# A change to a kernel

A Trainium2 kernel in Tile for eight cores. Each change is traced through the code before it is run; then its result is given, and at the end why.

## The inputs

From the reference program:

~~~python
kernel_name = 'mk_conv_attn_hybrid_d2_conv_nchw128_f0d9c6'
~~~

The reference program's inputs, by name, type and shape, before any split over the cores:

~~~text
x: bfloat16 [4, 128, 64, 64]
L0_conv_Wq: bfloat16 [64, 128]
L0_conv_sq: bfloat16 [64]
L0_conv_bq: bfloat16 [64]
L0_conv_Wk: bfloat16 [64, 128]
L0_conv_sk: bfloat16 [64]
L0_conv_bk: bfloat16 [64]
L0_conv_Wvg: bfloat16 [256, 128]
L0_conv_svg: bfloat16 [256]
L0_conv_bvg: bfloat16 [256]
L0_conv_Wp: bfloat16 [128, 128]
L0_conv_sp: bfloat16 [128]
L0_conv_bp: bfloat16 [128]
L1_attn_W: bfloat16 [128, 128]
L1_attn_b: bfloat16 [128]
L1_ffn_W: bfloat16 [128, 128]
L1_ffn_V: bfloat16 [128, 128]
L1_ffn_gamma: bfloat16 [128]
L1_ffn_beta: bfloat16 [128]
~~~

## The kernel

This version passes the check below. Parts that the changes do not touch are left out, as marked.

~~~python
import contextlib
import ml_dtypes
import numpy as np
import concourse.bass as bass
import concourse.tile as tile
from concourse import mybir
from concourse.libnrt import (
    PhysicalAddress,
    get_dma_mask_from_physical,
    logical_to_physical_core_id,
)
F32 = mybir.dt.float32
BF = mybir.dt.bfloat16
AF = mybir.ActivationFunctionType
ALU = mybir.AluOpType
GROUPS = [list(range(8))]
P = 128
NARMS = 512
SHIFT_B = 64.0
WARM = 6
LCH = 4
SUM_LO = 1e-30
SUM_HI = 1e30
VV_MAX = 1.25
def input_shard_spec():
    return {}
def _target(arm, rank, limit=16):
    lg = arm.logical - arm.logical % 8 + rank
    phys = logical_to_physical_core_id(lg, arm.node_id_4, trn_type="TRN2")
    mask = get_dma_mask_from_physical(arm.pa.phys, phys)
    engines = [e for e in range(16) if mask >> e & 1][:limit]
    assert len(engines) == limit
    pa = PhysicalAddress.from_phys(phys, node_id=arm.node_id_4)
    return pa.pnc, pa.rid, sum(1 << e for e in engines)
def fallback(tc, x, out, *, wqT, wkT, wvgT, wpT, w1, w2, vT, rowt, qk4, ones_bf, mhalf, consts, ident_bf, identg, gam, bet):
    nc = tc.nc
    v, a, pe, gp = nc.vector, nc.scalar, nc.tensor, nc.gpsimd
    X = mybir.AxisListType.X
    ident = consts[:, 0:128]
    with contextlib.ExitStack() as st:
# ... lines 41 to 44 left out
        t2T = big.tile([P, 4, 4096], F32, name="f_t2T")
        x2T = big.tile([P, 4, 4096], BF, name="f_x2T")
        bst = big.tile([P, 128, 6], F32, name="f_bst")
        w2T = big.tile([P, P], BF, name="f_w2T")
        def psum(dt=F32):
            return pss.tile([P, 512 if dt == F32 else 1024], dt, name="fs", tag="fs")
        def rsqrt(dst, var, eps):
            v.tensor_scalar(out=dst, in0=var, scalar1=eps, scalar2=None, op0=ALU.add)
            gp.tensor_tensor(out=dst, in0=dst, in1=mhalf[:, 0:1], op=ALU.pow)
        def layer_norm(src, dst):
            s6 = wk_.tile([P, 6], F32, name="fs6")
            mv = wk_.tile([P, 2], F32, name="fmv")
            rs = wk_.tile([P, 1], F32, name="frs")
            v.bn_stats(out=s6[:], in_=src)
            v.bn_aggr(out=mv[:], in_=s6[:])
            rsqrt(rs[:], mv[:, 1:2], 1e-5)
            v.tensor_scalar(out=dst, in0=src, scalar1=mv[:, 0:1], scalar2=rs[:], op0=ALU.subtract, op1=ALU.mult)
        def transposed(src, dst):
            t = psum(BF)
            pe.transpose(out=t[:, 0:128], in_=src, identity=ident_bf[:])
            v.tensor_copy(out=dst, in_=t[:, 0:128])
        def attend(q, keys, vals):
            m8 = wk_.tile([P, 8], F32, name="fm8")
# ... lines 68 to 71 left out
            nm = wk_.tile([P, 1], F32, name="fnm")
            v.tensor_reduce(out=nm[:], in_=m8[:], axis=X, op=ALU.max)
            v.tensor_scalar(out=nm[:], in0=nm[:], scalar1=-1.0, scalar2=None, op0=ALU.mult)
            o = pso.tile([P, 512], F32, name="fo", tag="fo")
            for c in range(8):
                s = psum()
                pe.matmul(s[:], lhsT=q, rhs=keys[:, c * 512 : (c + 1) * 512], start=True, stop=True)
                p = wk_.tile([P, 512], BF, name="fp")
# ... lines 80 to 83 left out
                pT = wk_.tile([P, 512], BF, name="fpT")
# ... lines 85 to 90 left out
            oc = wk_.tile([P, 129], F32, name="foc")
            v.tensor_copy(out=oc[:], in_=o[:, 0:129])
            r = wk_.tile([P, 1], F32, name="fr")
# ... lines 94 to 96 left out
        with tc.sbuf_pool(name="fbat", bufs=1) as bat:
            xk = bat.tile([P, 4096], BF, name="f_x")
            xn = bat.tile([P, 4096], BF, name="f_xn")
            q2T = xn
            qf = bat.tile([P, 4096], BF, name="f_q")
            kf = bat.tile([P, 4096], BF, name="f_k")
            va = bat.tile([P, 32, 132], BF, name="f_v")
            ga = bat.tile([P, 32, P], BF, name="f_g")
            t1 = bat.tile([P, 32, P], F32, name="f_t1")
            xl = bat.tile([P, 32, 132], BF, name="f_xl")
            gst = bat.tile([P, 8, 6], F32, name="f_gst")
            gm = bat.tile([P, 8], F32, name="f_gm")
            v.memset(va[:], 1.0)
            v.memset(xl[:], 1.0)
            with tc.For_i(0, 4, 1) as b:
# ... lines 112 to 133 left out
                for t in range(32):
# ... lines 135 to 138 left out
                    tmp = wk_.tile([P, P], BF, name="ftmp")
                    a.activation(tmp[:], s[:, 128:256], AF.Tanh, scale=0.5)
                    v.tensor_scalar(out=ga[:, t, :], in0=tmp[:], scalar1=0.25, scalar2=0.25, op0=ALU.mult, op1=ALU.add)
                with tc.For_i(0, 32, 1) as qt:
                    oc, r = attend(qf[0:64, bass.ds(qt * 128, 128)], kf[0:64, :], va)
                    tm = wk_.tile([P, P], BF, name="ftm")
                    v.tensor_scalar(out=tm[:], in0=oc[:, 0:128], scalar1=r[:, 0:1], scalar2=1.0, op0=ALU.mult, op1=ALU.add)
                    v.tensor_tensor(out=tm[:], in0=tm[:], in1=ga[:, bass.ds(qt, 1), :].rearrange("p t c -> p (t c)"), op=ALU.mult)
                    gT = wk_.tile([P, P], BF, name="fgT")
# ... lines 148 to 152 left out
                    tt = wk_.tile([P, P], F32, name="ftt")
                    v.tensor_copy(out=tt[:], in_=y[:, 0:128])
                    v.tensor_copy(out=t1[:, bass.ds(qt, 1), :].rearrange("p t c -> p (t c)"), in_=tt[:])
                    xx = wk_.tile([P, P], BF, name="fxx")
                    layer_norm(tt[:], xx[:])
                    v.tensor_copy(out=xl[:, bass.ds(qt, 1), 0:128].rearrange("p t c -> p (t c)"), in_=xx[:])
                    xT = wk_.tile([P, P], BF, name="fxT")
# ... lines 160 to 163 left out
                with tc.For_i(0, 32, 1) as qt:
                    oc, r = attend(q2T[:, bass.ds(qt * 128, 128)], q2T, xl)
                    t2 = wk_.tile([P, P], F32, name="ft2")
# ... lines 167 to 170 left out
                    xx = wk_.tile([P, P], BF, name="fxx2")
                    layer_norm(t2[:], xx[:])
                    xT = wk_.tile([P, P], BF, name="fxT2")
# ... lines 174 to 182 left out
        with tc.sbuf_pool(name="fscan", bufs=1) as sc:
            ys = sc.tile([P, 4097, 4], BF, name="f_ys")
            bn = sc.tile([P, 6], F32, name="f_bn")
            dg = sc.tile([P, P], BF, name="f_dg")
            w2aT = sc.tile([P, P], BF, name="f_w2aT")
# ... lines 188 to 196 left out
            with tc.For_i(0, 4096, 64) as t0:
                wx = wk_.tile([P, 4, 64], BF, name="fwx")
                v.tensor_copy(out=wx[:], in_=x2T[:, :, bass.ds(t0, 64)])
                y = wk_.tile([P, 65, 4], BF, name="fy")
# ... lines 201 to 207 left out
            for b in range(4):
                for c in range(0, 4096, 1024):
                    ob = wk_.tile([P, 1024], BF, name="fob")
                    v.tensor_tensor(out=ob[:], in0=t2T[:, b, c : c + 1024], in1=ys[:, 1 + c : 1025 + c, b], op=ALU.add)
                    nc.sync.dma_start(out=out[b, :, :, :].rearrange("c h w -> c (h w)")[:, c : c + 1024], in_=ob[:])
def kernel(tc, ins, outs):
# ... lines 214 to 218 left out
    gp = nc.gpsimd
# ... lines 220 to 227 left out
    seldram = nc.inline_tensor(np.tile(sel_np.reshape(1, 72), (P, 1)), name="sel_tab")
    outer = contextlib.ExitStack()
    ctx = contextlib.ExitStack()
    with outer, ctx:
        keep = outer.enter_context(tc.sbuf_pool(name="keep", bufs=1))
        cst = ctx.enter_context(tc.sbuf_pool(name="cst", bufs=1))
        wrk = ctx.enter_context(tc.sbuf_pool(name="wrk", bufs=3))
# ... lines 235 to 237 left out
        ps_o = ctx.enter_context(tc.psum_pool(name="ps_o", bufs=1))
        pid = nc.partition_id()
        batch = pid // 2
        half = pid % 2
        xk = cst.tile([P, 4096], BF, name="xk")
        consts = keep.tile([P, 384], F32, name="consts")
        mhalf0 = cst.tile([P, 1], F32, name="mhalf0")
# ... lines 245 to 252 left out
        def load(name, src, shape, eng):
            t = (keep if name in ("w1", "w2", "gam", "bet") else cst).tile(shape, BF, name="in_" + name)
            eng.dma_start(out=t[:], in_=src)
            return t
        col = lambda ap: ap.rearrange("(p one) -> p one", one=1)
        row = lambda ap: ap.rearrange("(one p) -> one p", one=1)
        warm = cst.tile([P, 1], F32, name="warm")
        a.activation(warm[:], mhalf0[:], AF.Exp)
        ident_bf = keep.tile([P, P], BF, name="ident_bf")
        rowt = keep.tile([1, 1024], BF, name="rowt")
        def load_row(name, c0, eng):
            n = ins[name].shape[0]
            eng.dma_start(out=rowt[0:1, c0 : c0 + n], in_=row(ins[name]))
# ... lines 266 to 276 left out
        wp = load("wp", ins["L0_conv_Wp"][:, :], [P, P], nc.sync)
# ... lines 278 to 282 left out
        selt = cst.tile([P, 9], F32, name="selt")
        nc.sync.dma_start(out=selt[:], in_=seldram[:, bass.ds(pid * 9, 9)])
        odd = selt[:, 8:9]
        VS = 132
        KVW = 512 + 4 * VS
        ones_bf = keep.tile([P, P], BF, name="ones_bf")
        ones32 = cst.tile([P, P], F32, name="ones32")
        gp.memset(ones32[:], 1.0)
        mhalf = keep.tile([P, 4], F32, name="mhalf")
        wkT = keep.tile([P, 2, P], BF, name="wkT")
        va = cst.tile([P, 32, VS], BF, name="va")
        kv_own = [cst.tile([P, KVW], BF, name=f"kvown{g}") for g in range(4)]
        kv_oth = [cst.tile([P, KVW], BF, name=f"kvoth{g}") for g in range(4)]
        bshift = cst.tile([P, 1], F32, name="bshift")
        v.memset(mhalf[:], -0.5)
        v.memset(ones_bf[:], 1.0)
        v.memset(wkT[:], 0.0)
        gp.memset(va[:, :, 128:129], 1.0)
        gp.memset(bshift[:], -SHIFT_B)
        for g in range(4):
            gp.memset(kv_own[g][:, 512:].rearrange("p (t c) -> p t c", c=VS)[:, :, 128:VS], 1.0)
        def psum(name, dt=F32):
            return ps_s.tile([P, 1024 if dt == F32 else 2048], dt, name=name, tag="s")
        gst = cst.tile([P, 5, 6], F32, name="gst")
        gacc = cst.tile([P, 4], F32, name="gacc")
        junk = cst.tile([P, 1024], BF, name="junk")
        for i, cs in enumerate((slice(2048, 3072), slice(3584, 4096))):
            n = cs.stop - cs.start
            a.activation(junk[:, 0:n], xk[:, cs], AF.Copy, accum_out=gacc[:, 2 * i : 2 * i + 1])
            a.activation(junk[:, 0:n], xk[:, cs], AF.Square, accum_out=gacc[:, 2 * i + 1 : 2 * i + 2])
        for i, c in enumerate((0, 1, 2, 3, 6)):
            v.bn_stats(out=gst[:, i, :], in_=xk[:, c * 512 : (c + 1) * 512])
        gmv = cst.tile([P, 2], F32, name="gmv")
        v.bn_aggr(out=gmv[:], in_=gst[:].rearrange("p a b -> p (a b)"))
        v.scalar_tensor_tensor(out=gmv[:, 1:2], in0=gmv[:, 0:1], scalar=gmv[:, 0:1], in1=gmv[:, 1:2], op0=ALU.mult, op1=ALU.add)
        pg = psum("pg")
        pe.matmul(pg[:, 0:2], lhsT=consts[:, 256:384], rhs=gacc[:, 0:2], start=True, stop=False)
        pe.matmul(pg[:, 0:2], lhsT=consts[:, 128:256], rhs=gmv[:], start=False, stop=False)
        pe.matmul(pg[:, 0:2], lhsT=consts[:, 256:384], rhs=gacc[:, 2:4], start=False, stop=True)
        gm = cst.tile([P, 4], F32, name="gm")
        v.tensor_copy(out=gm[:, 0:2], in_=pg[:, 0:2])
        v.scalar_tensor_tensor(out=gm[:, 2:3], in0=gm[:, 0:1], scalar=gm[:, 0:1], in1=gm[:, 1:2], op0=ALU.mult, op1=ALU.subtract)
        v.tensor_scalar(out=gm[:, 2:3], in0=gm[:, 2:3], scalar1=-1.0, scalar2=1e-5, op0=ALU.mult, op1=ALU.add)
        gp.tensor_tensor(out=gm[:, 3:4], in0=gm[:, 2:3], in1=mhalf[:, 0:1], op=ALU.pow)
        xn = [cst.tile([P, 512], BF, name=f"xn{i}") for i in range(8)]
        def xnorm(i, eng=v):
            eng.tensor_scalar(
                out=xn[i][:], in0=xk[:, i * 512 : (i + 1) * 512],
                scalar1=gm[:, 0:1], scalar2=gm[:, 3:4], op0=ALU.subtract, op1=ALU.mult,
            )
        def xn_tile(t):
            return xn[t // 4][:, (t % 4) * 128 : (t % 4 + 1) * 128]
        qk4 = keep.tile([P, 4], F32, name="qk4")
        bbc = cst.tile([P, 768], F32, name="bbc")
        wqT = keep.tile([P, P], BF, name="wqT")
        wvgT = keep.tile([P, 256], BF, name="wvgT")
        wpT = keep.tile([P, P], BF, name="wpT")
        w2p = keep.tile([P, P], BF, name="w2p")
        w2T = cst.tile([P, P], BF, name="w2T")
        vT = keep.tile([P, P], BF, name="vT")
        pw = psum("pw", BF)
        pe.transpose(out=pw[:, 0:64], in_=wq[:], identity=ident_bf[0:64, 0:64])
        pe.transpose(out=pw[:, 64:128], in_=wk[:], identity=ident_bf[0:64, 0:64])
        for j in range(2):
            pe.transpose(out=pw[:, 128 * (j + 1) : 128 * (j + 2)], in_=wvg[:, j, :], identity=ident_bf[:])
        v.tensor_copy(out=wqT[:].rearrange("p (z c) -> p z c", z=2), in_=pw[:, 0:64].unsqueeze(1).to_broadcast([P, 2, 64]))
        v.tensor_copy(out=wkT[:].rearrange("p a (z c) -> p (a z) c", z=2)[:, 0:4:3, :], in_=pw[:, 64:128].unsqueeze(1).to_broadcast([P, 2, 64]))
        pb = psum("pb")
        for k in range(2):
            c1 = min(1024, 256 + 512 * (k + 1))
            pe.matmul(pb[:, 512 * k : 512 * k + c1 - 256 - 512 * k], lhsT=ones_bf[0:1, :], rhs=rowt[0:1, 256 + 512 * k : c1], start=True, stop=True)
        v.tensor_copy(out=bbc[:], in_=pb[:, 0:768])
        pc = psum("pc")
        for k in range(4):
            for r in (0, 64):
                pe.matmul(pc[r : r + 64, k : k + 1], lhsT=rowt[0:1, 64 * k : 64 * k + 64], rhs=ones_bf[0:1, 0:1], start=True, stop=True, skip_group_check=True)
        v.tensor_copy(out=qk4[:], in_=pc[:, 0:4])
        v.tensor_scalar(out=qk4[:, 0:3:2], in0=qk4[:, 0:3:2], scalar1=0.125, scalar2=None, op0=ALU.mult)
        v.tensor_tensor(out=wvgT[:], in0=pw[:, 128:384], in1=bbc[:, 256:512], op=ALU.mult)
        qd = [cst.tile([P, 512], BF, name=f"qd{g}") for g in range(4)]
        kp = [cst.tile([P, 512], BF, name=f"kp{i}") for i in range(4)]
        ga = cst.tile([P, 16, P], BF, name="ga")
        def qproj(g):
            t = psum(f"pq{g}")
            pe.matmul(t[:, 0:512], lhsT=wqT[:], rhs=xn[g][:], start=True, stop=True)
            v.tensor_scalar(out=qd[g][:], in0=t[:, 0:512], scalar1=qk4[:, 2:3], scalar2=qk4[:, 0:1], op0=ALU.mult, op1=ALU.add)
        def kproj(i):
            t = psum(f"pk{i}")
            pe.matmul(t[:, 0:512], lhsT=wkT[:, 0, :], rhs=xn[i][:], start=True, stop=False)
            pe.matmul(t[:, 0:512], lhsT=wkT[:, 1, :], rhs=xn[4 + i][:], start=False, stop=True)
            if i == 0:
                a.activation(kp[i][:], t[:, 0:512], AF.Identity, bias=qk4[:, 1:2], scale=qk4[:, 3:4])
            else:
                v.tensor_scalar(out=kp[i][:], in0=t[:, 0:512], scalar1=qk4[:, 3:4], scalar2=qk4[:, 1:2], op0=ALU.mult, op1=ALU.add)
        def proj8(name, tiles, w0, pe_bias=False):
            t = psum(name)
            if pe_bias:
                for k in range(2):
                    pe.matmul(
                        t[:, 512 * k : 512 * k + 512].rearrange("p (t c) -> p t c", c=128), lhsT=ones_bf[0:1, :],
                        rhs=rowt[0:1, 256 + w0 : 256 + w0 + 128].unsqueeze(1).to_broadcast([1, 4, 128]), start=True, stop=False, skip_group_check=True,
                    )
            for n, tt in enumerate(tiles):
                pe.matmul(t[:, n * 128 : (n + 1) * 128], lhsT=xn_tile(tt), rhs=wvgT[:, w0 : w0 + 128], start=(n % 4 == 0 and not pe_bias), stop=True, skip_group_check=True)
            if pe_bias:
                return t[:].rearrange("p (t c) -> p t c", c=128)
            h = wr2.tile([P, 8, P], F32, name="hvg")
            v.tensor_tensor(
                out=h[:], in0=t[:].rearrange("p (t c) -> p t c", c=128),
                in1=bbc[:, w0 : w0 + 128].unsqueeze(1).to_broadcast([P, 8, 128]), op=ALU.add,
            )
            return h[:]
        va4 = va[:].rearrange("p (z t) c -> p z t c", z=2)
        def vproj(i):
            h = proj8(f"pv{i}", [4 * i + n for n in range(4)] + [16 + 4 * i + n for n in range(4)], 0, i == 0)
            a.activation(va4[:, :, 4 * i : 4 * i + 4, 0:128], h.rearrange("p (z t) c -> p z t c", z=2), AF.Tanh, scale=0.5)
        def gproj(i):
            h = proj8(f"pg{i}", [8 * i + n for n in range(8)], 128)
            tmp = wr2.tile([P, 8, P], BF, name="gtmp")
            a.activation(tmp[:], h, AF.Tanh, scale=0.5)
            v.tensor_scalar(out=ga[:, 8 * i : 8 * i + 8, :], in0=tmp[:], scalar1=0.25, scalar2=0.25, op0=ALU.mult, op1=ALU.add)
        def late_weights():
            v.tensor_scalar(out=w2p[:], in0=w2[:], scalar1=w2[:, 127:128], scalar2=None, op0=ALU.subtract)
            t = psum("pw3", BF)
            pe.transpose(out=t[:, 0:128], in_=wp[:], identity=ident_bf[:])
            pe.transpose(out=t[:, 128:256], in_=w2p[:], identity=ident_bf[:])
            pe.transpose(out=t[:, 256:384], in_=vv[:], identity=ident_bf[:])
            v.tensor_tensor(out=wpT[:], in0=t[:, 0:128], in1=bbc[:, 640:768], op=ALU.mult)
            v.tensor_copy(out=w2T[:], in_=t[:, 128:256])
            v.tensor_copy(out=vT[:], in_=t[:, 256:384])
            t = psum("pvv")
            pe.matmul(t[:, 0:128], lhsT=vv[:], rhs=vv[:], start=True, stop=True)
            v.tensor_reduce(out=vflag[:], in_=t[:, 0:128], axis=mybir.AxisListType.X, op=ALU.add, apply_absolute_value=True)
            v.tensor_scalar(out=vflag[:], in0=vflag[:], scalar1=VV_MAX, scalar2=None, op0=ALU.is_gt)
            v.tensor_scalar(out=identg[:], in0=ident, scalar1=gam[:, 0:1], scalar2=None, op0=ALU.mult)
        bcol = cst.tile([P, P], BF, name="bcol")
        gp.memset(bcol[:], 0.0)
        identg = keep.tile([P, P], F32, name="identg")
        sums = cst.tile([P, 32], F32, name="sums")
        vflag = cst.tile([P, 1], F32, name="vflag")
        flag_mine = cst.tile([P, 2], F32, name="flag_mine")
        flag_all = cst.tile([P, 8, 2], F32, name="flag_all")
        SW = 9 + WARM // 2
        stat_mine = cst.tile([P, SW], F32, name="stat_mine")
        gp.memset(stat_mine[:], 0.0)
        stat_all = cst.tile([P, 8, SW], F32, name="stat_all")
        outg = [cst.tile([P, 8, 512], BF, name=f"outg{g}") for g in range(4)]
        t1 = cst.tile([P, 16, P], F32, name="t1")
        t2T = cst.tile([P, 2048], F32, name="t2T")
        x2T = cst.tile([P, 8 + 2048], BF, name="x2T")
        gp.memset(x2T[:], 1.0)
        bst = cst.tile([P, 6, 6], F32, name="bst")
        shared = [t[:] for t in kv_oth] + [stat_all[:], flag_all[:]] + [t[:] for t in outg]
        cc = ctx.enter_context(tc.collective(replica_groups=GROUPS, shared_outs=shared, sems=10))
        def rsqrt_ln(src4, st, mv, rs, eps):
            n = len(src4)
            for s in range(n):
                v.bn_stats(out=st[:, s, :], in_=src4[s])
            for s in range(n):
                v.bn_aggr(out=mv[:, s, :], in_=st[:, s, :])
            v.tensor_scalar(out=rs[:, 0:n], in0=mv[:, 0:n, 1], scalar1=eps, scalar2=None, op0=ALU.add)
            gp.tensor_tensor(out=rs[:, 0:n], in0=rs[:, 0:n], in1=mhalf[:, 0:n], op=ALU.pow)
        def layer_norm(src4, eps, dst4):
            st = wrk.tile([P, 4, 6], F32, name="lnst")
            mv = wrk.tile([P, 4, 2], F32, name="lnmv")
            rs = wrk.tile([P, 4], F32, name="lnrs")
            rsqrt_ln(src4, st, mv, rs, eps)
            for s in range(len(src4)):
                v.tensor_scalar(out=dst4[s], in0=src4[s], scalar1=mv[:, s, 0:1], scalar2=rs[:, s : s + 1], op0=ALU.subtract, op1=ALU.mult)
        def epi_a(g, o):
            oc = wrk.tile([P, 4, VS], F32, name="oc")
            for h in range(2):
                v.tensor_copy(out=oc[:, 2 * h : 2 * h + 2, 0:129], in_=o[h][:, 0 : 2 * VS].rearrange("p (t c) -> p t c", c=VS)[:, :, 0:129])
            gp.tensor_copy(out=sums[:, 4 * g : 4 * g + 4], in_=oc[:, :, 128])
            rs = wrk.tile([P, 4], F32, name="rsa")
            gt = wrk.tile([P, 4, P], BF, name="gated")
            tm = wrk.tile([P, 4, P], BF, name="tma")
            v.reciprocal(out=rs[:], in_=oc[:, :, 128])
            for s in range(4):
                v.tensor_scalar(out=tm[:, s, :], in0=oc[:, s, 0:128], scalar1=rs[:, s : s + 1], scalar2=1.0, op0=ALU.mult, op1=ALU.add)
            v.tensor_tensor(out=gt[:], in0=tm[:], in1=ga[:, g * 4 : g * 4 + 4, :], op=ALU.mult)
            yield
            yield
            tp = psum(f"tpa{g}", BF)
            for s in range(4):
                pe.transpose(out=tp[:, s * 128 : (s + 1) * 128], in_=gt[:, s, :], identity=ident_bf[:])
            gT = wrk.tile([P, 512], BF, name="gT")
            v.tensor_copy(out=gT[:], in_=tp[:, 0:512])
            yield
            y = psum(f"ya{g}")
            for s in range(4):
                tt = g * 4 + s
                os_ = y[:, s * 128 : (s + 1) * 128]
                pe.matmul(os_, lhsT=xk[:, tt * 128 : (tt + 1) * 128], rhs=ident_bf[:], start=(s == 0), stop=False, skip_group_check=True)
                pe.matmul(os_, lhsT=gT[:, s * 128 : (s + 1) * 128], rhs=wpT[:], start=False, stop=True, skip_group_check=True)
            v.tensor_tensor(
                out=t1[:, g * 4 : g * 4 + 4, :], in0=y[:, 0:512].rearrange("p (t c) -> p t c", c=128),
                in1=bbc[:, 512:640].unsqueeze(1).to_broadcast([P, 4, 128]), op=ALU.add,
            )
            kv = kv_own[g]
            vv_ = kv[:, 512:].rearrange("p (t c) -> p t c", c=VS)
            layer_norm([t1[:, g * 4 + s, :] for s in range(4)], 1e-5, [vv_[:, s, 0:128] for s in range(4)])
            yield
            yield
            yield
            tp = psum(f"tpb{g}", BF)
            for s in range(4):
                pe.transpose(out=tp[:, s * 128 : (s + 1) * 128], in_=vv_[:, s, 0:128], identity=ident_bf[:])
            xT = wrk.tile([P, 512], BF, name="xT")
            v.tensor_copy(out=xT[:], in_=tp[:, 0:512])
# ... lines 493 to 496 left out
            for arm in tc.SwitchCoreId([mybir.EngineType.Pool], n=NARMS):
                pnc, rid, mask = _target(arm, (arm.logical % 8) ^ 1)
                cc.remote_dma(kv_oth[g][:], kv[:], remote_sem=cc.sems[g], pid=pnc, routing_id=rid, dma_engine_mask=mask)
            cc.wait_inc(cc.sems[g], 16, acquire=[kv_oth[g][:]])
            yield
        def epi_b(g, o, subs, slot):
            n = len(subs)
            s0 = g * 4 + subs[0]
            c0 = s0 * 128
            oc = wrk.tile([P, 4, VS], F32, name="oc")
            for h in range(len(o)):
                m = n // len(o)
                v.tensor_copy(out=oc[:, m * h : m * h + m, 0:129], in_=o[h][:, 0 : m * VS].rearrange("p (t c) -> p t c", c=VS)[:, :, 0:129])
            gp.tensor_copy(out=sums[:, 16 + s0 : 16 + s0 + n], in_=oc[:, 0:n, 128])
            rs = wrk.tile([P, 4], F32, name="rsb")
            t2 = wrk.tile([P, 4, P], F32, name="t2")
            v.reciprocal(out=rs[:, 0:n], in_=oc[:, 0:n, 128])
            for s in range(n):
                v.scalar_tensor_tensor(out=t2[:, s, :], in0=oc[:, s, 0:128], scalar=rs[:, s : s + 1], in1=t1[:, s0 + s, :], op0=ALU.mult, op1=ALU.add)
            x2 = wrk.tile([P, 4, P], BF, name="x2")
            layer_norm([t2[:, s, :] for s in range(n)], 1e-5, [x2[:, s, :] for s in range(n)])
            yield
            yield
            tp = psum(f"tpc{s0}", BF)
            for s in range(n):
                pe.transpose(out=tp[:, s * 128 : (s + 1) * 128], in_=x2[:, s, :], identity=ident_bf[:])
            v.tensor_copy(out=x2T[0:127, WARM + c0 : WARM + c0 + n * 128], in_=tp[0:127, 0 : n * 128])
            yield
            wx = psum(f"wx{s0}")
            pe.matmul(wx[:, 0 : n * 128], lhsT=w2T[:], rhs=x2T[:, WARM + c0 : WARM + c0 + n * 128], start=True, stop=True)
            v.bn_stats(out=bst[:, slot, :] if slot < 6 else stat_mine[:, 3:9], in_=wx[:, 0 : n * 128])
            yield
            tq = psum(f"tpd{s0}")
            for s in range(n):
                pe.transpose(out=tq[:, s * 128 : (s + 1) * 128], in_=t2[:, s, :], identity=ident)
            v.tensor_copy(out=t2T[:, c0 : c0 + n * 128], in_=tq[:, 0 : n * 128])
            yield
        pend = []
        def advance(n=1):
            for _ in range(n):
                for it in list(pend):
                    try:
                        next(it)
                    except StopIteration:
                        pend.remove(it)
        def front_a(g, j):
            s = psum(f"sa{g}_{j}")
            for k in range(2):
                r = slice(64 * k, 64 * k + 64)
                pe.matmul(s[:, k * 512 : (k + 1) * 512], lhsT=kp[j // 4][r, (j % 4) * 128 : (j % 4 + 1) * 128], rhs=qd[g][r, :], start=True, stop=True)
            p = ptp.tile([P, 1024], BF, name="pa", tag="p")
            a.activation(p[:], s[:], AF.Exp)
            return p
        def kv_tile(i):
            src = (kv_own, kv_oth)[i // 4 % 2][i // 8]
            s = i % 4
            return src[:, s * 128 : (s + 1) * 128], src[:, 512 + s * VS : 512 + s * VS + 129]
        def front_b(g, j):
            s = psum(f"sb{g}_{j}")
            for k in range(2):
                pe.matmul(s[:, k * 512 : (k + 1) * 512], lhsT=kv_tile(2 * j + k)[0], rhs=kv_own[g][:, 0:512], start=True, stop=True)
            p = ptp.tile([P, 1024], BF, name="pb", tag="p")
            a.activation(p[:], s[:], AF.Exp, bias=bshift[:, 0:1])
            return p
        def new_o(nm):
            return [ps_o.tile([P, 512], F32, name=f"o{h}{nm}", tag=f"o{h}") for h in range(2)]
        def av(o, p, vt, first, last):
            for s in range(4):
                pe.matmul(
                    o[s // 2][:, (s % 2) * VS : (s % 2) * VS + 129], lhsT=p[:, s * 128 : (s + 1) * 128], rhs=vt,
                    start=(first and s % 2 == 0), stop=last, skip_group_check=True,
                )
        probs = {}
        xnorm(0, v)
        xnorm(4, v)
        qproj(0)
        kproj(0)
        with tc.manual_schedule(engines={mybir.EngineType.PE}):
            probs["a", 0, 0] = front_a(0, 0)
            probs["a", 0, 1] = front_a(0, 1)
            vproj(0)
            for i in (1, 5, 2, 6, 3, 7):
                xnorm(i)
            hooks = {
                (0, 0): [lambda: kproj(1), lambda: vproj(1)],
                (0, 1): [lambda: kproj(2), lambda: vproj(2)],
                (0, 2): [lambda: kproj(3), lambda: vproj(3)],
                (0, 4): [lambda: qproj(1), lambda: gproj(0)],
                (0, 5): [late_weights],
                (0, 6): [lambda: gproj(1)],
                (1, 3): [lambda: qproj(2)],
                (2, 3): [lambda: qproj(3)],
            }
            for g in range(4):
                o = new_o(f"a{g}")
                for b in range(8):
                    for j in (2 * b + 2, 2 * b + 3):
                        gg, jj = g + j // 16, j % 16
# ... lines 595 to 605 left out
        LEAD = 17
        fronts = [(g, j) for g in range(4) for j in range(16)]
        nf = 0
        def run_fronts(upto):
            nonlocal nf
            while nf < min(upto, len(fronts)):
                probs[("b",) + fronts[nf]] = front_b(*fronts[nf])
                nf += 1
        run_fronts(2)
        for g in range(3):
            o = new_o(f"b{g}")
            for j in range(16):
# ... lines 618 to 621 left out
                for k in range(2):
                    av(o, p[:, k * 512 : (k + 1) * 512], kv_tile(2 * j + k)[1], j == 0 and k == 0, j == 15 and k == 1)
                advance(2 if g == 0 else (j % 2))
            pend.append(epi_b(g, o, [0, 1, 2, 3], g))
        run_fronts(64)
        for s in range(4):
            o = ps_o.tile([P, 512], F32, name=f"ol{s}", tag=f"o{s % 2}")
# ... lines 629 to 631 left out
                    o[:, 0:129], lhsT=p[:, (i % 2) * 512 + s * 128 : (i % 2) * 512 + (s + 1) * 128], rhs=kv_tile(i)[1],
                    start=(i == 0), stop=(i == 31),
                )
                if i % 8 == 7:
                    advance()
            pend.append(epi_b(3, [o], [s], 3 + s))
        while pend:
            advance()
        bmv = cst.tile([P, 2], F32, name="bmv")
        v.bn_aggr(out=bmv[:], in_=bst[:].rearrange("p a b -> p (a b)"))
        v.memset(stat_mine[:, 0:1], 1920.0)
        v.tensor_copy(out=stat_mine[:, 1:2], in_=bmv[:, 0:1])
        v.tensor_scalar(out=stat_mine[:, 2:3], in0=bmv[:, 1:2], scalar1=1920.0, scalar2=None, op0=ALU.mult)
        v.tensor_copy(out=stat_mine[0:127, 9:SW].bitcast(BF), in_=x2T[0:127, 2048 : 2048 + WARM])
        cc.remote_dma_broadcast_einops(stat_all[:], stat_mine[:], remote_sem=cc.sems[4], repeat="R p f -> S p R f")
        cc.wait_inc(cc.sems[4], 16, acquire=[stat_all[:]])
        bsum = cst.tile([P, 8], F32, name="bsum")
        w2aT = cst.tile([P, P], BF, name="w2aT")
        dg = cst.tile([P, P], BF, name="dg")
        v.bn_aggr(out=bsum[:, 0:2], in_=stat_all[:, :, 0:9])
        v.tensor_scalar(out=bsum[:, 2:3], in0=bsum[:, 1:2], scalar1=1e-5, scalar2=None, op0=ALU.add)
        gp.tensor_tensor(out=bsum[:, 3:4], in0=bsum[:, 2:3], in1=mhalf[:, 0:1], op=ALU.pow)
        v.tensor_scalar(out=dg[:], in0=identg[:], scalar1=bsum[:, 3:4], scalar2=None, op0=ALU.mult)
        pwa = psum("pwa")
        pe.matmul(pwa[:, 0:128], lhsT=w2p[:], rhs=dg[:], start=True, stop=False)
        v.tensor_scalar(out=bsum[:, 4:5], in0=gam[:], scalar1=bsum[:, 3:4], scalar2=-1.0, op0=ALU.mult, op1=ALU.mult)
        v.scalar_tensor_tensor(out=bcol[:, 127:128], in0=bsum[:, 0:1], scalar=bsum[:, 4:5], in1=bet[:], op0=ALU.mult, op1=ALU.add)
        pe.matmul(pwa[:, 0:128], lhsT=bcol[:], rhs=ident_bf[:], start=False, stop=True)
        v.tensor_copy(out=w2aT[:], in_=pwa[:, 0:128])
        hx = cst.tile([P, WARM, 8], F32, name="hx")
        v.tensor_tensor(
            out=hx[:], in0=stat_all[:, :, 9:SW].bitcast(BF).rearrange("p r f -> p f r"),
            in1=selt[:, 0:8].unsqueeze(1).to_broadcast([P, WARM, 8]), op=ALU.mult,
        )
        with nc.allow_low_precision("one summand is nonzero"):
            v.tensor_reduce(out=x2T[0:127, 0:WARM], in_=hx[0:127, :, :], axis=mybir.AxisListType.X, op=ALU.add)
        fl = cst.tile([P, 32], F32, name="fl")
        v.tensor_scalar(out=fl[:], in0=sums[:], scalar1=SUM_LO, scalar2=SUM_HI, op0=ALU.max, op1=ALU.min)
        v.tensor_tensor(out=fl[:], in0=fl[:], in1=sums[:], op=ALU.not_equal)
        v.tensor_reduce(out=flag_mine[:, 0:1], in_=fl[:], axis=mybir.AxisListType.X, op=ALU.max)
        v.tensor_copy(out=flag_mine[:, 1:2], in_=vflag[:])
        cc.remote_dma_broadcast_einops(flag_all[:], flag_mine[:], remote_sem=cc.sems[9], repeat="R p f -> S p R f")
        cc.wait_inc(cc.sems[9], 16, acquire=[flag_all[:]])
        NB = 512 // LCH
        y = []
        for blk in range(4):
            t = wrk.tile([P, NB], BF, name=f"y{blk}", tag=f"y{blk}")
            gp.memset(t[:], 0.5)
            y.append(t)
        x2v = x2T[:].rearrange("p (t l) -> p t l", l=LCH)
        def step(blk, st):
            s = psum(f"rn{st}_{blk}")
            c0 = blk * NB + st // LCH
            pe.matmul(s[:, 0:NB], lhsT=w2aT[:], rhs=x2v[:, c0 : c0 + NB, st % LCH], start=True, stop=False)
            pe.matmul(s[:, 0:NB], lhsT=vT[:], rhs=y[blk][:], start=False, stop=True)
            yn = wrk.tile([P, NB], BF, name=f"y{blk}", tag=f"y{blk}")
            a.activation(yn[:], s[:, 0:NB], AF.Sigmoid)
            if blk == 0 and st < WARM and (WARM - 1 - st) % LCH == 0:
                cf = (WARM - 1 - st) // LCH
                v.tensor_scalar(out=yn[:, cf : cf + 1], in0=yn[:, cf : cf + 1], scalar1=odd[:, 0:1], scalar2=None, op0=ALU.mult)
            y[blk] = yn
            if st >= WARM:
                j = st - WARM
                tview = t2T[:, blk * 512 : (blk + 1) * 512].rearrange("p (t l) -> p t l", l=LCH)[:, :, j]
                oview = outg[blk][:, 0, :].rearrange("p (t l) -> p t l", l=LCH)[:, :, j]
                v.tensor_tensor(out=oview, in0=tview, in1=yn[:], op=ALU.add)
        def finish():
            engs = [mybir.EngineType.Pool, mybir.EngineType.SP, mybir.EngineType.Activation]
            qs = (nc.sync, nc.scalar)
            for arm in tc.SwitchCoreId(engs, n=NARMS):
                r = arm.logical % 8
                if r == 0:
                    for blk in range(4):
                        dst = out[0, :, :, :].rearrange("c (z k h) w -> z k c (h w)", z=2, k=4)
                        qs[blk % 2].dma_start(out=dst[0, blk], in_=outg[blk][:, 0, :])
                    for blk in range(4):
                        cc.wait_inc(cc.sems[5 + blk], 56, acquire=[outg[blk][:, 1:8, :]])
                        qs[blk % 2].dma_start(out=dst[1, blk], in_=outg[blk][:, 1, :])
                        for b in range(1, 4):
                            dst2 = out[b, :, :, :].rearrange("c (z k h) w -> k c z (h w)", z=2, k=4)[blk]
                            qs[(b + blk) % 2].dma_start(out=dst2, in_=outg[blk][:, 2 * b : 2 * b + 2, :])
                else:
                    for blk in range(4):
                        pnc, rid, mask = _target(arm, 0, 8)
                        cc.remote_dma(outg[blk][:, r, :], outg[blk][:, 0, :], remote_sem=cc.sems[5 + blk], pid=pnc, routing_id=rid, dma_engine_mask=mask)
        E = mybir.EngineType
        with tc.manual_schedule(engines={E.PE, E.Activation, E.DVE, E.Pool, E.SP}):
            for st in range(WARM + LCH):
                for blk in range(4):
                    step(blk, st)
            finish()
            fsum = cst.tile([P, 1], F32, name="fsum")
            fint = cst.tile([P, 1], mybir.dt.int32, name="fint")
            v.tensor_reduce(out=fsum[:], in_=flag_all[:].rearrange("p r f -> p (r f)"), axis=mybir.AxisListType.X, op=ALU.add)
            pf = psum("pf")
            pe.matmul(pf[:, 0:1], lhsT=ones32[:], rhs=fsum[:], start=True, stop=True)
            v.tensor_copy(out=fint[:], in_=pf[:, 0:1])
            unsafe = nc.values_load(fint[0:1, 0:1], min_val=0, max_val=4096)
        ctx.close()
        with tc.If(unsafe > 0):
            fallback(
                tc, x, out, wqT=wqT, wkT=wkT, wvgT=wvgT, wpT=wpT, w1=w1, w2=w2, vT=vT, rowt=rowt, qk4=qk4,
                ones_bf=ones_bf, mhalf=mhalf, consts=consts, ident_bf=ident_bf, identg=identg, gam=gam, bet=bet,
            )
~~~

## The check

Each version is built for the chip and then run in the instruction-level simulator with its race detector on. The run must end, and the outputs must be finite and agree with the reference within bounds. A version can fail by a data race, a semaphore race, a deadlock, NaN or inf, wrong values, a read of memory that it has not written, or a refusal by the build. The simulator fills memory that was never written with NaN and refuses most reads of bytes that still belong to an earlier tile. Tile gives a tile its slot at its first write; tiles of one tag take their slots in the order in which the code first writes them, while other ready work may be reordered; a deadlock over slots is found when the kernel is built.

## Change 1, to the kernel above

~~~diff
--- before.py
+++ after.py
@@ -351,7 +351,7 @@
         for k in range(2):
             c1 = min(1024, 256 + 512 * (k + 1))
             pe.matmul(pb[:, 512 * k : 512 * k + c1 - 256 - 512 * k], lhsT=ones_bf[0:1, :], rhs=rowt[0:1, 256 + 512 * k : c1], start=True, stop=True)
-        v.tensor_copy(out=bbc[:], in_=pb[:, 0:768])
+        a.copy(bbc[:], pb[:, 0:768])
         pc = psum("pc")
         for k in range(4):
             for r in (0, 64):
@@ -365,15 +365,15 @@
         def qproj(g):
             t = psum(f"pq{g}")
             pe.matmul(t[:, 0:512], lhsT=wqT[:], rhs=xn[g][:], start=True, stop=True)
+            if g == 0:
+                a.activation(qd[g][:], t[:, 0:512], AF.Identity, bias=qk4[:, 0:1], scale=qk4[:, 2:3])
+                return
             v.tensor_scalar(out=qd[g][:], in0=t[:, 0:512], scalar1=qk4[:, 2:3], scalar2=qk4[:, 0:1], op0=ALU.mult, op1=ALU.add)
         def kproj(i):
             t = psum(f"pk{i}")
             pe.matmul(t[:, 0:512], lhsT=wkT[:, 0, :], rhs=xn[i][:], start=True, stop=False)
             pe.matmul(t[:, 0:512], lhsT=wkT[:, 1, :], rhs=xn[4 + i][:], start=False, stop=True)
-            if i == 0:
-                a.activation(kp[i][:], t[:, 0:512], AF.Identity, bias=qk4[:, 1:2], scale=qk4[:, 3:4])
-            else:
-                v.tensor_scalar(out=kp[i][:], in0=t[:, 0:512], scalar1=qk4[:, 3:4], scalar2=qk4[:, 1:2], op0=ALU.mult, op1=ALU.add)
+            v.tensor_scalar(out=kp[i][:], in0=t[:, 0:512], scalar1=qk4[:, 3:4], scalar2=qk4[:, 1:2], op0=ALU.mult, op1=ALU.add)
         def proj8(name, tiles, w0, pe_bias=False):
             t = psum(name)
             if pe_bias:
@@ -401,13 +401,15 @@
             tmp = wr2.tile([P, 8, P], BF, name="gtmp")
             a.activation(tmp[:], h, AF.Tanh, scale=0.5)
             v.tensor_scalar(out=ga[:, 8 * i : 8 * i + 8, :], in0=tmp[:], scalar1=0.25, scalar2=0.25, op0=ALU.mult, op1=ALU.add)
+        def wp_weights():
+            t = psum("pw3", BF)
+            pe.transpose(out=t[:, 0:128], in_=wp[:], identity=ident_bf[:])
+            v.tensor_tensor(out=wpT[:], in0=t[:, 0:128], in1=bbc[:, 640:768], op=ALU.mult)
         def late_weights():
             v.tensor_scalar(out=w2p[:], in0=w2[:], scalar1=w2[:, 127:128], scalar2=None, op0=ALU.subtract)
-            t = psum("pw3", BF)
-            pe.transpose(out=t[:, 0:128], in_=wp[:], identity=ident_bf[:])
+            t = psum("pw4", BF)
             pe.transpose(out=t[:, 128:256], in_=w2p[:], identity=ident_bf[:])
             pe.transpose(out=t[:, 256:384], in_=vv[:], identity=ident_bf[:])
-            v.tensor_tensor(out=wpT[:], in0=t[:, 0:128], in1=bbc[:, 640:768], op=ALU.mult)
             v.tensor_copy(out=w2T[:], in_=t[:, 128:256])
             v.tensor_copy(out=vT[:], in_=t[:, 256:384])
             t = psum("pvv")
@@ -433,7 +435,7 @@
         gp.memset(x2T[:], 1.0)
         bst = cst.tile([P, 6, 6], F32, name="bst")
         shared = [t[:] for t in kv_oth] + [stat_all[:], flag_all[:]] + [t[:] for t in outg]
-        cc = ctx.enter_context(tc.collective(replica_groups=GROUPS, shared_outs=shared, sems=10))
+        cc = ctx.enter_context(tc.collective(replica_groups=GROUPS, shared_outs=shared, sems=11))
         def rsqrt_ln(src4, st, mv, rs, eps):
             n = len(src4)
             for s in range(n):
@@ -503,16 +505,21 @@
             n = len(subs)
             s0 = g * 4 + subs[0]
             c0 = s0 * 128
-            oc = wrk.tile([P, 4, VS], F32, name="oc")
-            for h in range(len(o)):
-                m = n // len(o)
-                v.tensor_copy(out=oc[:, m * h : m * h + m, 0:129], in_=o[h][:, 0 : m * VS].rearrange("p (t c) -> p t c", c=VS)[:, :, 0:129])
-            gp.tensor_copy(out=sums[:, 16 + s0 : 16 + s0 + n], in_=oc[:, 0:n, 128])
             rs = wrk.tile([P, 4], F32, name="rsb")
             t2 = wrk.tile([P, 4, P], F32, name="t2")
-            v.reciprocal(out=rs[:, 0:n], in_=oc[:, 0:n, 128])
+            if n == 1:
+                ov, den = o[0][:, 0:128].unsqueeze(1), o[0][:, 128:129]
+                v.tensor_copy(out=sums[:, 16 + s0 : 17 + s0], in_=den)
+            else:
+                oc = wrk.tile([P, 4, VS], F32, name="oc")
+                m = n // len(o)
+                for h in range(len(o)):
+                    v.tensor_copy(out=oc[:, m * h : m * h + m, 0:129], in_=o[h][:, 0 : m * VS].rearrange("p (t c) -> p t c", c=VS)[:, :, 0:129])
+                ov, den = oc[:, :, 0:128], oc[:, 0:n, 128]
+                gp.tensor_copy(out=sums[:, 16 + s0 : 16 + s0 + n], in_=den)
+            v.reciprocal(out=rs[:, 0:n], in_=den)
             for s in range(n):
-                v.scalar_tensor_tensor(out=t2[:, s, :], in0=oc[:, s, 0:128], scalar=rs[:, s : s + 1], in1=t1[:, s0 + s, :], op0=ALU.mult, op1=ALU.add)
+                v.scalar_tensor_tensor(out=t2[:, s, :], in0=ov[:, s, :], scalar=rs[:, s : s + 1], in1=t1[:, s0 + s, :], op0=ALU.mult, op1=ALU.add)
             x2 = wrk.tile([P, 4, P], BF, name="x2")
             layer_norm([t2[:, s, :] for s in range(n)], 1e-5, [x2[:, s, :] for s in range(n)])
             yield
@@ -566,26 +573,36 @@
                     o[s // 2][:, (s % 2) * VS : (s % 2) * VS + 129], lhsT=p[:, s * 128 : (s + 1) * 128], rhs=vt,
                     start=(first and s % 2 == 0), stop=last, skip_group_check=True,
                 )
+        def keep_warm(n, rhs, tag, lhsT=ones_bf):
+            t = ps_o.tile([P, 512], F32, name="idle" + tag, tag="o0")
+            for _ in range(n):
+                pe.matmul(t[:, 0 : rhs.free_size()], lhsT=lhsT[:], rhs=rhs, start=True, stop=True)
         probs = {}
         xnorm(0, v)
         xnorm(4, v)
         qproj(0)
         kproj(0)
+        keep_warm(9, xk[:, 3072:3584], "h")
         with tc.manual_schedule(engines={mybir.EngineType.PE}):
             probs["a", 0, 0] = front_a(0, 0)
             probs["a", 0, 1] = front_a(0, 1)
-            vproj(0)
             for i in (1, 5, 2, 6, 3, 7):
                 xnorm(i)
+            kproj(1)
+            vproj(0)
             hooks = {
-                (0, 0): [lambda: kproj(1), lambda: vproj(1)],
-                (0, 1): [lambda: kproj(2), lambda: vproj(2)],
-                (0, 2): [lambda: kproj(3), lambda: vproj(3)],
-                (0, 4): [lambda: qproj(1), lambda: gproj(0)],
-                (0, 5): [late_weights],
-                (0, 6): [lambda: gproj(1)],
-                (1, 3): [lambda: qproj(2)],
-                (2, 3): [lambda: qproj(3)],
+                (0, 0): [lambda: vproj(1)],
+                (0, 1): [lambda: kproj(2)],
+                (0, 2): [lambda: vproj(2)],
+                (0, 3): [lambda: kproj(3)],
+                (0, 4): [lambda: vproj(3)],
+                (0, 5): [lambda: qproj(1)],
+                (0, 6): [lambda: gproj(0)],
+                (0, 7): [wp_weights],
+                (1, 5): [lambda: qproj(2)],
+                (2, 2): [lambda: gproj(1)],
+                (2, 5): [lambda: qproj(3)],
+                (3, 2): [late_weights],
             }
             for g in range(4):
                 o = new_o(f"a{g}")
@@ -635,8 +652,10 @@
                 if i % 8 == 7:
                     advance()
             pend.append(epi_b(3, [o], [s], 3 + s))
+        keep_warm(24, kv_own[0][:, 0:256], "t0")
         while pend:
             advance()
+        keep_warm(10, x2T[:, WARM + 1792 : WARM + 2048], "t1")
         bmv = cst.tile([P, 2], F32, name="bmv")
         v.bn_aggr(out=bmv[:], in_=bst[:].rearrange("p a b -> p (a b)"))
         v.memset(stat_mine[:, 0:1], 1920.0)
@@ -645,6 +664,7 @@
         v.tensor_copy(out=stat_mine[0:127, 9:SW].bitcast(BF), in_=x2T[0:127, 2048 : 2048 + WARM])
         cc.remote_dma_broadcast_einops(stat_all[:], stat_mine[:], remote_sem=cc.sems[4], repeat="R p f -> S p R f")
         cc.wait_inc(cc.sems[4], 16, acquire=[stat_all[:]])
+        keep_warm(10, stat_all[:].rearrange("p r f -> p (r f)"), "t2", ones32)
         bsum = cst.tile([P, 8], F32, name="bsum")
         w2aT = cst.tile([P, P], BF, name="w2aT")
         dg = cst.tile([P, P], BF, name="dg")
@@ -670,8 +690,8 @@
         v.tensor_tensor(out=fl[:], in0=fl[:], in1=sums[:], op=ALU.not_equal)
         v.tensor_reduce(out=flag_mine[:, 0:1], in_=fl[:], axis=mybir.AxisListType.X, op=ALU.max)
         v.tensor_copy(out=flag_mine[:, 1:2], in_=vflag[:])
-        cc.remote_dma_broadcast_einops(flag_all[:], flag_mine[:], remote_sem=cc.sems[9], repeat="R p f -> S p R f")
-        cc.wait_inc(cc.sems[9], 16, acquire=[flag_all[:]])
+        cc.remote_dma_broadcast_einops(flag_all[:], flag_mine[:], remote_sem=cc.sems[10], repeat="R p f -> S p R f")
+        cc.wait_inc(cc.sems[10], 16, acquire=[flag_all[:]])
         NB = 512 // LCH
         y = []
         for blk in range(4):
@@ -694,26 +714,27 @@
                 j = st - WARM
                 tview = t2T[:, blk * 512 : (blk + 1) * 512].rearrange("p (t l) -> p t l", l=LCH)[:, :, j]
                 oview = outg[blk][:, 0, :].rearrange("p (t l) -> p t l", l=LCH)[:, :, j]
-                v.tensor_tensor(out=oview, in0=tview, in1=yn[:], op=ALU.add)
+                (gp if blk == 3 else v).tensor_tensor(out=oview, in0=tview, in1=yn[:], op=ALU.add)
+        pieces = [(0, 0, 256), (0, 256, 256), (1, 0, 512), (2, 0, 512), (3, 0, 512)]
         def finish():
             engs = [mybir.EngineType.Pool, mybir.EngineType.SP, mybir.EngineType.Activation]
             qs = (nc.sync, nc.scalar)
+            rows = out.rearrange("b c (z h) w -> b c z (h w)", z=2)
             for arm in tc.SwitchCoreId(engs, n=NARMS):
                 r = arm.logical % 8
                 if r == 0:
                     for blk in range(4):
-                        dst = out[0, :, :, :].rearrange("c (z k h) w -> z k c (h w)", z=2, k=4)
-                        qs[blk % 2].dma_start(out=dst[0, blk], in_=outg[blk][:, 0, :])
-                    for blk in range(4):
-                        cc.wait_inc(cc.sems[5 + blk], 56, acquire=[outg[blk][:, 1:8, :]])
-                        qs[blk % 2].dma_start(out=dst[1, blk], in_=outg[blk][:, 1, :])
+                        qs[blk % 2].dma_start(out=rows[0, :, 0, 512 * blk : 512 * blk + 512], in_=outg[blk][:, 0, :])
+                    for i, (blk, c0, n) in enumerate(pieces):
+                        cc.wait_inc(cc.sems[5 + i], 56, acquire=[outg[blk][:, 1:8, c0 : c0 + n]])
+                        t0 = 512 * blk + c0
+                        qs[i % 2].dma_start(out=rows[0, :, 1, t0 : t0 + n], in_=outg[blk][:, 1, c0 : c0 + n])
                         for b in range(1, 4):
-                            dst2 = out[b, :, :, :].rearrange("c (z k h) w -> k c z (h w)", z=2, k=4)[blk]
-                            qs[(b + blk) % 2].dma_start(out=dst2, in_=outg[blk][:, 2 * b : 2 * b + 2, :])
+                            qs[(b + i) % 2].dma_start(out=rows[b, :, :, t0 : t0 + n], in_=outg[blk][:, 2 * b : 2 * b + 2, c0 : c0 + n])
                 else:
-                    for blk in range(4):
+                    for i, (blk, c0, n) in enumerate(pieces):
                         pnc, rid, mask = _target(arm, 0, 8)
-                        cc.remote_dma(outg[blk][:, r, :], outg[blk][:, 0, :], remote_sem=cc.sems[5 + blk], pid=pnc, routing_id=rid, dma_engine_mask=mask)
+                        cc.remote_dma(outg[blk][:, r, c0 : c0 + n], outg[blk][:, 0, c0 : c0 + n], remote_sem=cc.sems[5 + i], pid=pnc, routing_id=rid, dma_engine_mask=mask)
         E = mybir.EngineType
         with tc.manual_schedule(engines={E.PE, E.Activation, E.DVE, E.Pool, E.SP}):
             for st in range(WARM + LCH):
~~~

### Trace

1. The diff, hunk by hunk.
 - `bbc` is filled from `pb` by `a.copy`, not by VectorE.
 - `qproj(0)` evicts on ScalarE; `kproj(0)` moves to VectorE.
 - `wp_weights` is split from `late_weights`: PSUM tag "s", tiles `pw3` and `pw4`.
 - `sems=10` becomes 11.
 - `epi_b` with n == 1 reads `o[0]` in PSUM directly, without `oc`.
 - `keep_warm` adds matmuls into `ps_o` tag "o0", called four times.
 - The hooks are redistributed; `kproj(1)` precedes the g loop, and `vproj(0)` follows `kproj(1)`.
 - The flag broadcast goes from semaphore 9 to 10.
 - `step` gives block 3's final add to GpSimd.
 - `finish` sends five pieces on `sems[5..9]`; `rows` replaces `dst` and `dst2`.

2. ScalarE evictions. `a.copy(bbc[:], pb[:, 0:768])` reads fp32 PSUM and writes fp32 SBUF, both open to ScalarE. The two `pe.matmul` calls into `pb` cover 0:512 and 512:768, so all 768 columns are written. For `qd[0]`, Identity with scale `qk4[:, 2:3]` and bias `qk4[:, 0:1]` gives t·qk4[2] + qk4[0], the old multiply and add. The Trainium skill's ScalarE page states ACTIVATE as func(scale·in + bias), so the operand roles are right. `kproj(0)` uses the formula already used for i = 1..3.

3. The hooks: does any front or value product meet an unwritten tile? The lines that call the hooks and `av` are partly left out; printed are b = 0..7 and fronts 2b+2, 2b+3.
 - `kp[1]` is first needed by j = 4, at b = 1; it is now produced before the loop, after `xnorm(1)` and `xnorm(5)`.
 - `kp[2]`: j = 8 at b = 3, produced under (0, 1). `kp[3]`: j = 12 at b = 5, produced under (0, 3).
 - `qd[1]`: combined index 16 is at b = 7, produced under (0, 5). `qd[2]` and `qd[3]` have the same margin, at (1, 5) and (2, 5).
 - With fronts two ahead, value products at b use j = 2b, 2b+1. Then `vproj(1)` is needed at b = 2, `vproj(2)` at b = 4, `vproj(3)` at b = 6; they stand at 0, 2 and 4.
 Margins of one or more blocks make the order inside a block irrelevant, if keys are (g, b), which their range suggests.

4. Gate and weights. `gproj(0)` at (0, 6) fills `ga` 0..7 for `epi_a(0)` and `epi_a(1)`. `gproj(1)` at (2, 2) fills 8..15; the reader `epi_a(2)` takes `g * 4` = 8 upward and needs group 2's finished `o`. `wpT` is written at (0, 7), while its first reader is the `ya0` stage of `epi_a(0)`. `w2T`, `vT`, `identg` and `vflag` are written at (3, 2); their readers are `epi_b`, the recurrence and the flags, all later. `pw4` writes and reads only 128:384. No stale read appears here.

5. Does the fixed PE order cycle over tag "s"? Each moved projection writes one psum tile and has consumers on ScalarE or VectorE that need only earlier results: `kproj(1)` needs `xn[1]` and `xn[5]`; `vproj(0)` needs `xn[0]` and `xn[4]`. `hvg` is still taken in the order v1, v2, v3, g0, g1. No consumer waits on a later PE instruction, so there is no cycle.

6. `epi_b`, n == 1. Are the operands legal? `ov` is [P, 1, 128], `den` [P, 1]. `scalar_tensor_tensor` has `ov` in PSUM, and `t1` and `rs` in SBUF, so it has one PSUM tensor. The Trainium skill's PSUM page says a second PSUM tensor would read as zeros and that GpSimd cannot access PSUM. The sums copy uses `v.tensor_copy`, which satisfies the latter. Its columns are 28..31 of 32. For n == 4 the Pool copy still reads `oc`.

7. Does `keep_warm(24, ..., "t0")` overwrite an accumulator still to be read? Tag o0 receives ol0, ol2, then idle t0; o1 receives ol1, ol3. `epi_b` for s = 2 is appended after ol2 and first advanced at i = 7 of s = 3, where all reads of ol2 precede its first yield. They are thus traced before idle t0, which waits for their release. The s = 3 generator starts later, in `while pend`, but its bank is o1. For s = 0 and s = 1 the reads are traced in the following s loops, before reuse. Holding PSUM longer does not join the two chains.

8. The other warm operands.
 - "h": `xk[:, 3072:3584]` is the slice for which `bn_stats` uses c = 6, already consumed; 512 columns fit one bank, and o0's next user is `new_o`.
 - "t0": `kv_own[0][:, 0:256]` is also what `front_b` multiplies.
 - "t1": columns 1798..2053 of `x2T`, width 2056, wholly preset to 1.0 by memset.
 - "t2": `stat_all` has 8 × 12 = 96 fp32 columns, with `ones32` also fp32, after the acquire on `sems[4]`.
 Could the packed halo yield NaN as fp32? Columns 9..11 hold pairs of bf16 layer-norm values, whose upper half sets a finite exponent; row 127 is zero from `gp.memset(stat_mine[:], 0.0)`. Sums remain finite. Every idle matmul has `start=True`, and nothing reads its output.

9. Block 3 on GpSimd: `tview`, `yn` and `oview` are all SBUF, with matching [P, 128] shapes. For tag y3 with three slots, the seed occupies 0, st 0 and 1 take 1 and 2, st 2 reuses 0 after st 0's matmul; at st 9 the slot is that of st 6, so ScalarE waits for Pool's st 6 add. That add depends only on the older sigmoid. The Pool cores work partition by partition, and the outgoing DMA depends on the finished `outg[3]`, which Tile semaphores order. The order closes.

10. Pieces. Widths 256 + 256 + 512 + 512 + 512 = 2048. For i = 0..4 the semaphores are 5, 6, 7, 8, 9; the flag takes 10, and indices 0..10 need 11. Each piece gets seven senders with eight engines each, 56 in all. Had the flag stayed on 9 it would have mixed with piece 4; it moved. Senders write only `[:, r, c0:c0+n]`, and receivers acquire that same range for ranks 1..7. Rank 0 writes only row 0 locally.

11. Output map. `rows` is [4, 128, 2, 2048]; for i = 1, t0 = 256; for i = 4, t0 = 1536 and the end is 2048. `rows[b, :, :, t0:t0+n]` and `outg[blk][:, 2b:2b+2, c0:c0+n]` are both [128, 2, n]; rank 2b+z matches batch b, half z. The old k block was eight image rows, 512 positions, so the values go to the same addresses. Both DMA queues are HWDGE without a cast.

12. The riskiest new access is idle t0 on o0 next to direct PSUM reads by `epi_b`; `pend.append(epi_b(3, [o], [s], 3 + s))` followed by the next s loop's `advance()` puts ol2's reads first, and ol3 is on `tag=f"o{s % 2}"`, o1. Semaphore renumbering closes as well. What remains is builder handling of `rhs.free_size()` and the left-out hook lines. The forecast is a pass.

Verdict before the run: it passes the check (chance of passing: 82 in 100).

### Result

The version passed the check.

## Why change 1 passed

A near version produced NaN or inf:

~~~text
concourse.bass_interp.WorkerFailure: Worker process crashed during simulation: 1 (exit code 1), 4 (exit code 1), 5 (exit code 1), 6 (exit code 1), 7 (exit code 1), 8 (exit code 1)
Worker 1 raised bass_rust.NonfiniteError: stat_all_269 has 33 nan elements, 0.13427734375%
(The other workers' errors are in this exception's `raised`, and on stderr.)
~~~

From that version to this one:

~~~diff
--- before.py
+++ after.py
@@ -574,8 +574,8 @@
                     start=(first and s % 2 == 0), stop=last, skip_group_check=True,
                 )
-        def keep_warm(n, rhs, tag):
+        def keep_warm(n, rhs, tag, lhsT=ones_bf):
             t = ps_o.tile([P, 512], F32, name="idle" + tag, tag="o0")
             for _ in range(n):
-                pe.matmul(t[:, 0 : rhs.free_size()], lhsT=ones_bf[:], rhs=rhs, start=True, stop=True)
+                pe.matmul(t[:, 0 : rhs.free_size()], lhsT=lhsT[:], rhs=rhs, start=True, stop=True)
         probs = {}
         xnorm(0, v)
@@ -665,5 +665,5 @@
         cc.remote_dma_broadcast_einops(stat_all[:], stat_mine[:], remote_sem=cc.sems[4], repeat="R p f -> S p R f")
         cc.wait_inc(cc.sems[4], 16, acquire=[stat_all[:]])
-        keep_warm(14, stat_all[:].rearrange("p r f -> p (r f)").bitcast(BF), "t2")
+        keep_warm(10, stat_all[:].rearrange("p r f -> p (r f)"), "t2", ones32)
         bsum = cst.tile([P, 8], F32, name="bsum")
         w2aT = cst.tile([P, P], BF, name="w2aT")
~~~

The place most easily broken is the idle matmul on the received statistics. This version calls `keep_warm(10, stat_all[:].rearrange("p r f -> p (r f)"), "t2", ones32)`, so the matmul reads `stat_all` as the fp32 tile it is. Per rank that is 9 statistic words and 3 words of packed bf16 halo: 12, and 96 over eight ranks.

The near version read the same bytes through `.bitcast(BF)`. Each fp32 statistic then became two bf16 numbers, and its low half is arbitrary mantissa bits; where the eight bits under that half's sign are all ones, the bf16 value is NaN or inf. The message, `stat_all_269 has 33 nan elements, 0.13427734375%`, fits: 33 / 0.0013427734375 = 24576 = 128 · 192, the bf16 view's size, twice 96 columns. So the bf16 view of the whole tile is what was refused, and the idle matmul is its only printed reader: `hx` views just `9:SW` as bf16, 8 · 6 = 48 columns.

The opposite reinterpretation is safe here: an fp32 word made of two bf16 halo values takes its sign and exponent from the upper value, and a finite bf16 gives a finite fp32. Row 127 stays zero from `gp.memset(stat_mine[:], 0.0)`. That the idle result is never read does not help, because the operand itself is checked; the message shows this rule. `ones32` keeps both operands fp32.

On a chip. No chip run of this version is shown, and a pass in the simulator leaves that open.

The trace in hindsight. The forecast was right. Step 8 decided it: it asked about the packed halo read as fp32 and closed it by the upper half's exponent; the 8 × 12 = 96 count holds. It did not mention the reverse view.

Step 3 says "`vproj(1)` is needed at b = 2, `vproj(2)` at b = 4, `vproj(3)` at b = 6; they stand at 0, 2 and 4". Those margins hold only on the inferred front order, since the loop's hook calls are left out; the pass settles that doubt for the simulator.

Step 9's slot account (seed 0, st 9 reusing st 6's slot) recounts correctly. Step 10's 7 × 8 = 56 and eleven semaphores hold, and `wait_inc` itself holds no engine: this core's later reads and writes of what it acquires wait for the count. The pass also settles `rhs.free_size()`.

To carry over. When a warming or dummy matmul reads a buffer that packs several dtypes, check every word under the operand's dtype for NaN patterns, even if its result is unused: fp32 bits viewed as bf16 can be NaN, while pairs of finite bf16 values viewed as fp32 cannot.
